# A change to a kernel

A Trainium2 kernel in Tile for eight cores. Each change is traced through the code before it is run; then its result is given, and at the end why.

## The inputs

From the reference program:

~~~python
kernel_name = 'mk_rec_standalone_d1_rec_r8_6b3016'
~~~

The reference program's inputs, by name, type and shape, before any split over the cores:

~~~text
r_x: bfloat16 [512, 40, 64]
L0_rec_Wq0: bfloat16 [128, 64]
L0_rec_Wk0: bfloat16 [128, 64]
L0_rec_Wv0: bfloat16 [128, 64]
L0_rec_Wr0: bfloat16 [128, 64]
L0_rec_lnw0: bfloat16 [128]
L0_rec_lnb0: bfloat16 [128]
L0_rec_Wq1: bfloat16 [128, 128]
L0_rec_Wk1: bfloat16 [128, 128]
L0_rec_Wv1: bfloat16 [128, 128]
L0_rec_Wr1: bfloat16 [128, 128]
L0_rec_lnw1: bfloat16 [128]
L0_rec_lnb1: bfloat16 [128]
L0_rec_Wq2: bfloat16 [128, 128]
L0_rec_Wk2: bfloat16 [128, 128]
L0_rec_Wv2: bfloat16 [128, 128]
L0_rec_Wr2: bfloat16 [128, 128]
L0_rec_lnw2: bfloat16 [128]
L0_rec_lnb2: bfloat16 [128]
L0_rec_Wf: bfloat16 [1, 5120]
L0_rec_bf: bfloat16 [1]
~~~

## The kernel

This version passes the check below. Parts that the changes do not touch are left out, as marked.

~~~python
import concourse.bass as bass
from concourse import mybir
FP = mybir.dt.float32
BF = mybir.dt.bfloat16
U32 = mybir.dt.uint32
AF = mybir.ActivationFunctionType
OP = mybir.AluOpType
ET = mybir.EngineType
P0 = "L0_rec_"
B, F, E = 64, 40, 64
CHUNKS = [4, 4, 4, 4, 4, 2]
FIRST = [sum(CHUNKS[:i]) for i in range(len(CHUNKS))]
NBLK = 22
EPS = 1e-5
def input_shard_spec():
    return {"r_x": (("core_a", "core_b", "hbm"), None, None)}
def kernel(tc, ins, outs):
# ... lines 18 to 20 left out
    xt = x[:, :, :].rearrange("b f i -> (b f) i")
    nchunk = len(CHUNKS)
    with (
# ... lines 24 to 26 left out
        tc.manual_schedule(engines={ET.PE, ET.DVE, ET.Activation, ET.Pool, ET.SP}),
    ):
        w0 = cp.tile([128, 4, E], BF, name="w0")
        wn = cp.tile([128, 2, 4, 128], BF, name="wn")
        lnrow = cp.tile([128, 128], BF, name="lnrow")
# ... lines 32 to 55 stand in the diff
        warm = cp.tile([128, 512], BF, name="warm")
        nc.vector.memset(warm[:].bitcast(U32), 0)
        identf = cp.tile([128, 128], FP, name="identf")
        nc.gpsimd.affine_select(
            out=identf[:], in_=onesf[:], pattern=[[1, 128]], compare_op=OP.is_equal,
            fill=0.0, base=0, channel_multiplier=-1,
        )
        banks = ps.tile([128, 8, 512], FP, name="banks")
        cur = []
        def bank(shape, dt=FP, i=0):
            v = banks[:, cur[i], :]
            if dt == BF:
                v = v.bitcast(BF)
            n = 1
            for d in shape[1:]:
                n *= d
            v = v[0 : shape[0], 0:n]
            if len(shape) == 3:
                v = v.rearrange("p (a b) -> p a b", b=shape[2])
# ... lines 75 to 81 stand in the diff
        mk0 = cp.tile([128, 3], FP, name="mk0")
# ... lines 83 to 91 stand in the diff
            vt.append(wp.tile([120, nb, 2, 65], BF, name=f"vt{c}"))
            ec.append(wp.tile([120, 2, nb * 40], BF, name=f"ec{c}"))
            Ex.append(wp.tile([120, 2 * n + 8], BF, name=f"Ex{c}"))
# ... lines 95 to 125 stand in the diff
        onesc = cp.tile([128, 1], BF, name="onesc")
# ... lines 127 to 149 stand in the diff
            nc.vector.memset(meanc[:], 1.0 / 128)
        lnf = cp.tile([128, 6], FP, name="lnf")
        lnb = cp.tile([128, 6], BF, name="lnb")
        def prep_ln_pe():
            pln = T["pln"] = bank([128, 128], BF)
            nc.tensor.transpose(pln[:], lnrow[:], ident[:])
        def prep_ln_ev():
            nc.vector.tensor_copy(out=lnf[:], in_=T["pln"][:, 0:6])
            nc.vector.tensor_copy(out=lnb[:], in_=T["pln"][:, 0:6])
        def prep_w_pe(l):
# ... lines 160 to 173 stand in the diff
            pb = T["pb", l] = bank([128, 2], FP)
            wr = T["wr", l]
            bcol = lnb[:, 2 * l - 1 : 2 * l]
            nc.tensor.matmul(pb[:, 0:1], wr[:, 0, :], bcol, start=True, stop=True)
            nc.tensor.matmul(pb[:, 1:2], wr[:, 2, :], bcol, start=True, stop=False)
            nc.tensor.matmul(pb[:, 1:2], wr[:, 3, :], bcol, start=False, stop=True)
        def prep_bias(l):
            nc.vector.tensor_scalar(out=W[l][1][:], in0=T["pb", l][:, 0:1], scalar1=0.125, scalar2=None, op0=OP.mult)
            nc.vector.tensor_copy(out=W[l][2][:], in_=T["pb", l][:, 1:2])
        def prep_f_pe():
# ... lines 184 to 196 stand in the diff
            nc.vector.tensor_copy(out=G[:], in_=T["pg"][:, 0:F])
            ks = cp.tile([1, 1], FP, name="ks")
            nc.vector.tensor_reduce(out=ks[:], in_=T["pg"][0:1, F : 2 * F], axis=mybir.AxisListType.X, op=OP.add)
            nb_ = cp.tile([1, 1], FP, name="nb_")
            nc.vector.tensor_scalar(out=nb_[:], in0=ks[:], scalar1=bfs[:], scalar2=-1.0, op0=OP.add, op1=OP.mult)
            W[3] = [G, nb_]
        Drs = cp.tile([120, NBLK], FP, name="Drs")
        RL = cp.tile([120, 3, 2 * NBLK], FP, name="RL")
        W = {
            l: [cp.tile([128, 4, 128], BF, name=f"WT{l}"), cp.tile([128, 1], FP, name=f"bq{l}"), cp.tile([128, 1], FP, name=f"br{l}")]
# ... lines 207 to 227 stand in the diff
            nc.tensor.matmul(pk[:], W[l][0][:, 1, :], hT[c][:, 0:n], start=True, stop=True)
# ... lines 229 to 237 stand in the diff
            else:
# ... lines 239 to 245 stand in the diff
            if eng == "Act":
                nc.scalar.activation(dst, s, AF.Identity)
            elif eng == "DVE":
                nc.vector.tensor_copy(out=dst, in_=s)
            else:
                nc.gpsimd.tensor_scalar(out=dst, in0=s, scalar1=1.0, scalar2=1.0, op0=OP.mult, op1=OP.mult)
        def A_v(eng, l, c):
            nb, bpb, bs, n, M = geo(c)
            dst = vt[c][0:bs, :, :, 0:64]
            s = T["pv", c][0:bs].rearrange("p n (h d) -> p n h d", h=2)
            if eng == "Act":
                nc.scalar.activation(dst, s, AF.Identity)
            else:
                nc.vector.tensor_copy(out=dst, in_=s)
        def B_pe(l, c):
# ... lines 261 to 266 stand in the diff
                        r = slice(64 * hh, 64 * hh + 64)
                        o = (i * bpb + b) * bs
                        nc.tensor.matmul(
                            S[hh][0:M, i * 40 : i * 40 + 40],
                            kx[c][r, o : o + M],
                            qT[c][r, i * bs + b * 40 : i * bs + b * 40 + 40],
                            start=(b == 0), stop=(b == bpb - 1),
                        )
        def B_exp(eng, l, c):
            nb, bpb, bs, n, M = geo(c)
            nc.scalar.activation(ec[c][:], T["S", c][0:bs, :, 0 : nb * 40], AF.Exp)
        def B_ex(b, eng, l, c):
            nb, bpb, bs, n, M = geo(c)
# ... lines 280 to 286 left out
        def C_pe(l, c):
            nb, bpb, bs, n, M = geo(c)
            if nb == 4:
                O = T["O", c] = banks[:, cur[0] : cur[0] + 2, 0 : nb * 65].rearrange("p h (n d) -> p h n d", d=65)
            else:
# ... lines 292 to 298 stand in the diff
        def rl_of(l, c):
            nb, bpb, bs, n, M = geo(c)
            return RL[:, l, 2 * FIRST[c] : 2 * FIRST[c] + 2 * nb].rearrange("p (h n) -> p h n", h=2)
        def C_rl(eng, l, c):
            nb, bpb, bs, n, M = geo(c)
            nc.vector.reciprocal(out=rl_of(l, c), in_=T["O", c][0:bs, :, :, 64])
        def C_tmp(eng, l, c):
            nb, bpb, bs, n, M = geo(c)
            nc.vector.tensor_tensor(
                out=tmp[c][:].rearrange("p n (h d) -> p h n d", h=2), in0=T["O", c][0:bs, :, :, 0:64],
                in1=rl_of(l, c).unsqueeze(3).broadcast_to([bs, 2, nb, 64]), op=OP.mult,
            )
# ... lines 311 to 323 stand in the diff
                if l == 0:
                    nc.vector.tensor_scalar(out=yT[c][:, 0:n], in0=T["py", c][:], scalar1=0.0, scalar2=None, op0=OP.max)
                else:
                    nc.vector.tensor_scalar(out=yT[c][:, 0:n], in0=T["py", c][:], scalar1=W[l][2][:], scalar2=0.0, op0=OP.add, op1=OP.max)
            elif l == 0:
                nc.scalar.activation(yT[c][:, 0:n], T["py", c][:], AF.Relu)
            else:
                nc.scalar.activation(yT[c][:, 0:n], T["py", c][:], AF.Relu, bias=W[l][2][:])
        def D_sq(eng, l, c):
            nb, bpb, bs, n, M = geo(c)
# ... lines 334 to 338 left out
        def D_yg(eng, l, c):
            nb, bpb, bs, n, M = geo(c)
# ... lines 341 to 346 left out
        def E_pe(l, c):
            nb, bpb, bs, n, M = geo(c)
            st = T["st", c] = bank([128, nb, 3], FP)
# ... lines 350 to 356 left out
        def E_m2(eng, l, c):
            nb, bpb, bs, n, M = geo(c)
            m2 = T["m2", c] = wp.tile([bs, nb], FP, tag=f"m2{c}", name=f"m2{l}_{c}")
            nc.scalar.activation(m2[:], T["st", c][0:bs, :, 0], AF.Square)
        def E_var(eng, l, c):
            nb, bpb, bs, n, M = geo(c)
            var = T["var", c] = wp.tile([bs, nb], FP, tag=f"var{c}", name=f"var{l}_{c}")
            nc.vector.tensor_tensor(out=var[:], in0=T["st", c][0:bs, :, 1], in1=T["m2", c][:], op=OP.subtract)
# ... lines 365 to 371 stand in the diff
            nc.scalar.activation(ln[:], T["ve", c][:], AF.Ln)
        def E_rs(eng, l, c):
            nb, bpb, bs, n, M = geo(c)
            r = T["rs", c] = wp.tile([bs, nb], FP if l == 2 else BF, tag=f"rs{c}_{l // 2}", name=f"rs{l}_{c}")
            nc.scalar.activation(r[:], T["ln", c][:], AF.Exp, scale=-0.5)
        def F_pbc(l, c):
            nb, bpb, bs, n, M = geo(c)
# ... lines 379 to 383 left out
                )
        def F_h(eng, l, c):
            nb, bpb, bs, n, M = geo(c)
            nc.vector.tensor_tensor(out=hT[c][:, 0:n], in0=yT[c][:, 0:n], in1=T["pbc", c][:], op=OP.mult)
# ... lines 388 to 394 stand in the diff
        flag = cp.tile([1, 1], mybir.dt.int32, name="flag")
        def guard_clamp(eng, l, n):
            e = nc.gpsimd if eng == "Pool" else nc.vector
            e.tensor_scalar(out=clam[:, l : l + n], in0=RL[:, l : l + n], scalar1=1e-30, scalar2=1e30, op0=OP.max, op1=OP.min)
        def guard_eq(eng, l, n):
# ... lines 400 to 404 left out
        def guard_pe():
            T["ok"] = bank([1, 2], FP)
            nc.tensor.matmul(T["ok"], onesf[0:120, 0:1], okc[:], start=True, stop=True)
        def guard_flag():
            s1 = cp.tile([1, 1], FP, name="oksum")
            nc.vector.tensor_reduce(out=s1[:], in_=T["ok"], axis=mybir.AxisListType.X, op=OP.add)
            nc.vector.tensor_scalar(out=flag[:], in0=s1[:], scalar1=120.0 * 6 * NBLK - 0.5, scalar2=None, op0=OP.is_lt)
        ops = []
        def op(fn, eng, deps=(), prio=0.0, alloc=None, frees=(), ready=0.0):
# ... lines 414 to 452 stand in the diff
            for c in range(nchunk):
                nb, bpb, bs, n, M = geo(c)
                P = l * nchunk + c
                k = n / 360
                u = (l, c)
                def S(fn):
                    return lambda fn=fn, l=l, c=c: fn(l, c)
                def V(fn):
                    return lambda e, fn=fn, l=l, c=c: fn(e, l, c)
                hin = X["h", l - 1, c]
                wd = WD[l]
                bias = 93 if l else 0
                aq = op(S(A_pq), {"PE": 20 + n * PEC}, [hin, *wd], P, "g")
# ... lines 466 to 474 stand in the diff
                be = op(V(B_exp), {"Act": 50 + nb * 80 * 0.84}, [bp], P, frees=[bp])
                bx = [
                    op(lambda e, l=l, c=c, b=b: B_ex(b, e, l, c), {"Pool": 230 + nb * 80 * 0.84, "DVE": 125 + nb * 80 * 0.27}, [be], P)
                    for b in range(bpb)
# ... lines 479 to 482 left out
                ct = op(V(C_tmp), {"DVE": 70 + nb * 128 * 1.04}, [cr], P, frees=[cp_])
                dp = op(S(D_pe), {"PE": 20 + 2 * n * PEC}, [ct], P, "g")
                dr = op(V(D_relu), {"Act": 50 + n * 0.84 + bias, "DVE": 65 + n * 1.04 + (60 if l else 0)}, [dp], P, frees=[dp])
                ds = op(V(D_sq), {"DVE": 68 + n * 0.52, "Act": 93 + n * 0.84, "Pool": 230 + n * 2.3}, [dr], P)
                dg = op(V(D_yg), {"DVE": 68 + n * 0.52, "Pool": 230 + n * 2.3}, [dr, *WD[3]], P) if l == 2 else None
# ... lines 488 to 501 stand in the diff
        g4 = op(lambda e: guard_eq(e, 2, 1), {"DVE": 115}, [g3], 3 * nchunk)
        g5 = op(lambda: guard_pe(), {"PE": 60}, [g2, g4], 3 * nchunk, "g")
        op(lambda e: guard_flag(), {"DVE": 130}, [g5], 3 * nchunk, frees=[g5])
        def schedule():
            slots = [0.0] * 8
            slot = {}
            free = {"PE": 0.0, "DVE": 0.0, "Act": 0.0, "Pool": 0.0}
            fin, start, where, ready = {}, {}, {}, {}
            left = [len(o["deps"]) for o in ops]
            users = [[] for _ in ops]
            for i, o in enumerate(ops):
                for d in o["deps"]:
# ... lines 514 to 520 stand in the diff
                    return min((max(slots[k], slots[k + 1]), k) for k in range(7))
                return min((slots[k], k) for k in range(8))
            for i in range(len(ops)):
                if left[i] == 0:
                    enter(i)
            while avail:
                best = None
                for i in avail:
                    o = ops[i]
                    r = ready[i]
                    if o["alloc"]:
# ... lines 532 to 538 stand in the diff
                st, _, i, e = best
                o = ops[i]
                avail.discard(i)
                start[i], where[i] = st, e
                fin[i] = st + o["eng"][e] * (1.6 if e == "PE" and st < 3400 else 1)
# ... lines 544 to 557 left out
        start, fin, where, slot = schedule()
# ... lines 559 to 567 left out
        def slow_path(mine):
            def sl(k, shape, dt=FP):
                cur[:] = [k]
                return bank(shape, dt)
            xb = cp.tile([F, 2, E], BF, name="s_x")
            hb = cp.tile([128, F], BF, name="s_h")
            qb = cp.tile([128, F], BF, name="s_q")
# ... lines 575 to 595 left out
            with tc.For_i(0, B, 1) as b:
                for d in range(2):
                    nc.sync.dma_start(out=xb[:, d, :], in_=x[bass.ds(b, 1), :, :].rearrange("b f i -> (b f) i"))
                px = sl(0, [128, F], BF)
                nc.tensor.transpose(px, xb[:].rearrange("p d i -> p (d i)"), ident[0:F, 0:F])
# ... lines 601 to 609 stand in the diff
                        pk = sl(2, [128, F])
# ... lines 611 to 617 stand in the diff
                        r = slice(64 * h, 64 * h + 64)
                        nc.tensor.matmul(banks[0:F, 4 + h, 0:F], qb[r, :], kb[r, :], start=True, stop=True)
                    S2 = banks[0:F, 4:6, 0:F]
                    nc.vector.tensor_reduce(out=mx[:], in_=S2, axis=mybir.AxisListType.X, op=OP.max)
                    nc.vector.tensor_tensor(out=Pe[:], in0=S2, in1=mx[:].unsqueeze(2).broadcast_to([F, 2, F]), op=OP.subtract)
# ... lines 623 to 625 left out
                    nc.vector.tensor_tensor(out=Pn[:], in0=Pe[:], in1=li[:].unsqueeze(2).broadcast_to([F, 2, F]), op=OP.mult)
                    pt = sl(6, [F, 2, F], BF)
                    for h in range(2):
                        nc.tensor.transpose(pt[:, h, :], Pn[:, h, :], ident[0:F, 0:F])
                    nc.vector.tensor_copy(out=Pt[:], in_=pt)
# ... lines 631 to 637 stand in the diff
                        nc.scalar.activation(yb[:], py, AF.Relu, bias=W[l][2][:])
                    nc.vector.tensor_tensor(out=y2[:], in0=yb[:], in1=yb[:], op=OP.mult)
                    st = sl(1, [F, 3])
                    nc.tensor.matmul(st[:, 0:1], yb[:], meanc[:], start=True, stop=True)
                    nc.tensor.matmul(st[:, 1:2], y2[:], meanc[:], start=True, stop=True)
# ... lines 643 to 651 left out
                    else:
                        nc.scalar.activation(rf[:], lg[:], AF.Exp, scale=-0.5)
                        nc.vector.tensor_tensor(out=yG[:], in0=yb[:], in1=W[3][0][:], op=OP.mult)
                        nc.tensor.matmul(st[:, 2:3], yG[:], onesc[:], start=True, stop=True)
                        nc.vector.tensor_tensor(out=dd[:], in0=st[:, 2:3], in1=rf[:], op=OP.mult)
                        pz1 = sl(2, [1, 1])
                        nc.tensor.matmul(pz1, onesf[0:F, 0:1], dd[:], start=True, stop=True)
                        nc.scalar.activation(e0[:], pz1, AF.Exp, scale=-1.0, bias=W[3][1][:])
# ... lines 660 to 679 stand in the diff
        every = cp.tile([1, 8, B], BF, name="every")
        with tc.collective(replica_groups=[list(range(8))], shared_outs=[every[:]], sems=1) as cc:
            (recv,) = cc.sems
            inc = cc.remote_dma_broadcast_einops(every[:], mine[:], remote_sem=recv, repeat="R p f -> S p R f")
            cc.wait_inc(recv, inc, acquire=[every[:]])
        nc.sync.dma_start(out=out[:, :].rearrange("n o -> o n"), in_=every[:].rearrange("p r f -> p (r f)"))
~~~

## The check

Each version is built for the chip and then run in the instruction-level simulator with its race detector on. The run must end, and the outputs must be finite and agree with the reference within bounds. A version can fail by a data race, a semaphore race, a deadlock, NaN or inf, wrong values, a read of memory that it has not written, or a refusal by the build. The simulator fills memory that was never written with NaN and refuses most reads of bytes that still belong to an earlier tile. Tile gives a tile its slot at its first write; tiles of one tag take their slots in the order in which the code first writes them, while other ready work may be reordered; a deadlock over slots is found when the kernel is built.

## Change 1, to the kernel above

~~~diff
--- before.py
+++ after.py
@@ -32,24 +32,30 @@
         wf = cp.tile([F, 128], BF, name="wf")
         bfs = cp.tile([1, 1], BF, name="bfs")
         xa = [wp.tile([120, nb, E], BF, name=f"xa{c}") for c, nb in enumerate(CHUNKS)]
-        rows = [(40 * (B - 3 * FIRST[c]) // nb if c == nchunk - 1 else 120) for c, nb in enumerate(CHUNKS)]
         nc.vector.memset(xa[-1][:].bitcast(U32), 0)
-        def xdma(eng, c):
-            nb = CHUNKS[c]
+        def xdma(c):
             t0 = FIRST[c] * 120
-            eng.dma_start(out=xa[c][0 : rows[c]], in_=xt[t0 : t0 + rows[c] * nb, :].rearrange("(p k) i -> p k i", k=nb))
-        xdma(nc.sync, 0)
+            full = min(CHUNKS[c], (B * F - t0) // 120)
+            nc.sync.dma_start(out=xa[c][:, 0:full, :], in_=xt[t0 : t0 + full * 120, :].rearrange("(k p) i -> p k i", p=120))
+            t0 += full * 120
+            if full < CHUNKS[c]:
+                nc.sync.dma_start(out=xa[c][0 : B * F - t0, full, :], in_=xt[t0 : B * F, :])
+        def wdma(l):
+            for i, n in enumerate("qkvr"):
+                nc.sync.dma_start(out=wn[:, l - 1, i, :], in_=ins[f"{P0}W{n}{l}"][:, :])
         nc.scalar.dma_start(out=w0[:, 0, :], in_=ins[f"{P0}Wq0"][:, :])
+        xdma(0)
         nc.scalar.dma_start(out=w0[:, 1, :], in_=ins[f"{P0}Wk0"][:, :])
         nc.sync.dma_start(out=w0[:, 2, :], in_=ins[f"{P0}Wv0"][:, :])
         nc.sync.dma_start(out=w0[:, 3, :], in_=ins[f"{P0}Wr0"][:, :])
-        for c in range(1, nchunk):
-            xdma(nc.sync, c)
-        for i, n in enumerate("qkvr"):
-            nc.sync.dma_start(out=wn[:, 0, i, :], in_=ins[f"{P0}W{n}1"][:, :])
-        XREADY = [2300 + (1130 + 565 * c if c else 0) for c in range(nchunk)]
-        WREADY = {1: 6000 + 565 * nchunk, 2: 12000 + 565 * nchunk}
-        LNREADY = 9500 + 565 * nchunk
+        xdma(1)
+        xdma(2)
+        wdma(1)
+        for c in range(3, nchunk):
+            xdma(c)
+        XREADY = [2400, 4100, 4700, 7600, 8200, 9300, 9900, 10500][: nchunk]
+        WREADY = {1: 7000, 2: 15500}
+        LNREADY = 13000
         nc.scalar.preload_act_table_set("natural_log_exp_and_others")
         onesf = cp.tile([128, 128], FP, name="onesf")
         nc.vector.memset(onesf[:], 1.0)
@@ -75,7 +81,7 @@
             elif len(shape) == 4:
                 v = v.rearrange("p (a b c) -> p a b c", b=shape[2], c=shape[3])
             return v
-        for i in range(5):
+        for i in range(4):
             nc.tensor.matmul(banks[:, 7, :], warm[:, 0:128], warm[:], start=True, stop=True)
         ident = cp.tile([128, 128], BF, name="ident")
         nc.vector.tensor_copy(out=ident[:], in_=identf[:])
@@ -83,9 +89,10 @@
         nc.gpsimd.affine_select(out=mk0[:], in_=onesf[:, 0:3], pattern=[[-40, 3]], compare_op=OP.is_ge, fill=0.0, base=0, channel_multiplier=1)
         mask = cp.tile([128, 3], FP, name="mask")
         nc.gpsimd.affine_select(out=mask[:], in_=mk0[:], pattern=[[40, 3]], compare_op=OP.is_ge, fill=0.0, base=39, channel_multiplier=-1)
-        kx, qT, hT, vt, ec, Ex, tmp, yT, sq = ([] for _ in range(9))
+        xh, kx, qT, hT, vt, ec, Ex, tmp, yT, sq = ([] for _ in range(10))
         for c, nb in enumerate(CHUNKS):
             n = nb * 120
+            xh.append(wp.tile([128, n // 2 + 8], BF, name=f"xh{c}"))
             kx.append(wp.tile([128, 3 * n + 8], BF, name=f"kx{c}"))
             qT.append(wp.tile([128, n], BF, name=f"qT{c}"))
             hT.append(wp.tile([128, n + 8], BF, name=f"hT{c}"))
@@ -95,31 +102,27 @@
             tmp.append(wp.tile([120, nb, 128], BF, name=f"tmp{c}"))
             yT.append(wp.tile([128, n + 8], BF, name=f"yT{c}"))
             sq.append(wp.tile([128, n + 8], BF, name=f"sq{c}"))
-        W0T = cp.tile([128, 2, 128], BF, name="W0T")
-        L0 = cp.tile([128, 128], BF, name="L0")
-        def init_chunk(c, eng):
-            eng.memset(kx[c][:].bitcast(U32), 0)
-            eng.memset(vt[c][:, :, :, 64:65], 1.0)
-        def init_small(c, eng):
+        L0 = cp.tile([128, 2, 128], BF, name="L0")
+        W0T = cp.tile([128, 2, 2, 128], BF, name="W0T")
+        def init_kx(c, eng, h):
+            n = CHUNKS[c] * 180
+            eng.memset(kx[c][:, h * n : h * n + n + 8].bitcast(U32), 0)
+        nc.vector.memset(L0[:].bitcast(U32), 0)
+        nc.vector.memset(W0T[:].bitcast(U32), 0)
+        for c in range(nchunk):
+            init_kx(c, nc.gpsimd, 0)
+            nc.gpsimd.memset(vt[c][:, :, :, 64:65], 1.0)
             n = CHUNKS[c] * 120
-            eng.memset(hT[c][:, n:].bitcast(U32), 0)
-            eng.memset(Ex[c][:, 2 * n :].bitcast(U32), 0)
-            eng.memset(yT[c][:, n:].bitcast(U32), 0)
-            eng.memset(sq[c][:, n:].bitcast(U32), 0)
-        nc.vector.memset(W0T[64:128].bitcast(U32), 0)
-        nc.vector.memset(L0[64:128].bitcast(U32), 0)
-        init_chunk(0, nc.gpsimd)
-        init_chunk(1, nc.gpsimd)
-        for c in range(nchunk):
-            init_small(c, nc.vector)
-        nc.gpsimd.memset(lnrow[:].bitcast(U32), 0)
-        for c in range(2, nchunk):
-            init_chunk(c, nc.gpsimd)
+            nc.vector.memset(xh[c][:, n // 2 :].bitcast(U32), 0)
+            nc.vector.memset(hT[c][:, n:].bitcast(U32), 0)
+            nc.vector.memset(Ex[c][:, 2 * n :].bitcast(U32), 0)
+            nc.vector.memset(yT[c][:, n:].bitcast(U32), 0)
+            nc.vector.memset(sq[c][:, n:].bitcast(U32), 0)
+        nc.vector.memset(lnrow[:].bitcast(U32), 0)
         for l in range(3):
             nc.sync.dma_start(out=lnrow[2 * l : 2 * l + 1, :], in_=ins[f"{P0}lnw{l}"][:].rearrange("(o d) -> o d", o=1))
             nc.sync.dma_start(out=lnrow[2 * l + 1 : 2 * l + 2, :], in_=ins[f"{P0}lnb{l}"][:].rearrange("(o d) -> o d", o=1))
-        for i, n in enumerate("qkvr"):
-            nc.sync.dma_start(out=wn[:, 1, i, :], in_=ins[f"{P0}W{n}2"][:, :])
+        wdma(2)
         nc.sync.dma_start(out=wf[:], in_=ins[f"{P0}Wf"][:, :].rearrange("o (f d) -> (o f) d", d=128))
         nc.sync.dma_start(out=bfs[:], in_=ins[f"{P0}bf"][:].rearrange("(o d) -> o d", o=1))
         cen = cp.tile([128, 128], BF, name="cen")
@@ -127,23 +130,29 @@
         meanc = cp.tile([128, 1], BF, name="meanc")
         T = {}
         def prep0_pl():
-            pl = T["pl"] = [bank([64, 64], FP, h) for h in range(2)]
+            pl = T["pl"] = banks[:, cur[0] : cur[0] + 2, 0:64]
             for h in range(2):
-                nc.tensor.matmul(pl[h], w0[64 * h : 64 * h + 64, 0, :], w0[64 * h : 64 * h + 64, 1, :], start=True, stop=True)
+                w = w0[64 * h : 64 * h + 64]
+                for t in range(2):
+                    nc.tensor.matmul(pl[64 * t : 64 * t + 64, h, :], w[:, 0, :], w[:, 1, :], start=True, stop=True)
         def cpy(eng, dst, src):
             if eng == "Act":
                 nc.scalar.activation(dst, src, AF.Identity)
             else:
                 nc.vector.tensor_copy(out=dst, in_=src)
         def prep0_pl_ev(eng):
-            for h in range(2):
-                cpy(eng, L0[0:64, 64 * h : 64 * h + 64], T["pl"][h])
+            for t in range(2):
+                r = slice(64 * t, 64 * t + 64)
+                cpy(eng, L0[r, :, r], T["pl"][r])
         def prep0_pw():
-            pt = T["pw0"] = bank([64, 2, 128], BF)
+            pt = T["pw0"] = bank([128, 2, 128], BF)
             for i in range(2):
-                nc.tensor.transpose(pt[:, i, :], w0[:, 2 + i, :], ident[:])
+                for t in range(2):
+                    nc.tensor.transpose(pt[64 * t : 64 * t + 64, i, :], w0[:, 2 + i, :], ident[:])
         def prep0_pw_ev(eng):
-            cpy(eng, W0T[0:64], T["pw0"][:])
+            for t in range(2):
+                r = slice(64 * t, 64 * t + 64)
+                cpy(eng, W0T[r, :, t, :], T["pw0"][r])
         def prep_const():
             nc.vector.tensor_scalar(out=cen[:], in0=identf[:], scalar1=-1.0 / 128, scalar2=None, op0=OP.add)
             nc.vector.memset(onesc[:], 1.0)
@@ -160,14 +169,15 @@
             pw = T["pw", l] = bank([128, 4, 128], BF)
             for i in range(4):
                 nc.tensor.transpose(pw[:, i, :], wn[:, l - 1, i, :], ident[:])
-        def prep_wl(l):
-            wl = T["wl", l] = cp.tile([128, 4, 128], BF, name=f"wl{l}")
-            nc.vector.tensor_scalar(out=wl[:], in0=T["pw", l][:], scalar1=lnf[:, 2 * l - 2 : 2 * l - 1], scalar2=None, op0=OP.mult)
-            wr = T["wr", l] = cp.tile([128, 4, 128], BF, name=f"wr{l}")
-            nc.vector.tensor_copy(out=wr[:], in_=T["pw", l][:])
+        cw = {l: cp.tile([128, 128], BF, name=f"cw{l}") for l in (1, 2, 3)}
+        def prep_cw(eng, l):
+            nc.gpsimd.tensor_scalar(out=cw[l][:], in0=cen[:], scalar1=lnf[:, 2 * l - 2 : 2 * l - 1], scalar2=1.0, op0=OP.mult, op1=OP.mult)
+        def prep_wr(eng, l):
+            T["wr", l] = cp.tile([128, 4, 128], BF, name=f"wr{l}")
+            cpy(eng, T["wr", l][:], T["pw", l])
         def prep_wc(l):
             pc = T["pc", l] = bank([128, 4, 128], FP)
-            nc.tensor.matmul(pc[:], cen[:], T["wl", l][:], start=True, stop=True)
+            nc.tensor.matmul(pc, cw[l][:], T["wr", l][:], start=True, stop=True)
         def prep_wt(eng, l):
             cpy(eng, W[l][0][:], T["pc", l][:])
         def prep_pb(l):
@@ -184,13 +194,11 @@
             pf = T["pf"] = bank([128, F], BF)
             nc.tensor.transpose(pf[:], wf[:], ident[0:F, 0:F])
         def prep_f_ev():
-            gl = T["gl"] = cp.tile([128, F], BF, name="gl")
-            nc.vector.tensor_scalar(out=gl[:], in0=T["pf"][:], scalar1=lnf[:, 4:5], scalar2=None, op0=OP.mult)
             wfT = T["wfT"] = cp.tile([128, F], BF, name="wfT")
             nc.vector.tensor_copy(out=wfT[:], in_=T["pf"][:])
         def prep_f_pg():
             pg = T["pg"] = bank([128, 2 * F], FP)
-            nc.tensor.matmul(pg[:, 0:F], cen[:], T["gl"][:], start=True, stop=True)
+            nc.tensor.matmul(pg[:, 0:F], cw[3][:], T["wfT"][:], start=True, stop=True)
             nc.tensor.matmul(pg[0:1, F : 2 * F], lnb[:, 5:6], T["wfT"][:], start=True, stop=True)
         def prep_f_G():
             G = cp.tile([128, F], BF, name="G")
@@ -207,21 +215,26 @@
             for l in (1, 2)
         }
         def xt_pe(c):
-            nb = CHUNKS[c]
-            px = T["px", c] = bank([128, nb, 120], BF)
-            for k in range(nb):
-                for d in range(2):
-                    nc.tensor.transpose(px[64 * d : 64 * d + 64, k, :], xa[c][:, k, :], ident[0:120, 0:120])
+            nh = CHUNKS[c] // 2
+            px = T["px", c] = bank([128, nh, 120], BF)
+            for i in range(nh):
+                nc.tensor.transpose(px[:, i, :], xa[c][:, 2 * i : 2 * i + 2, :].rearrange("p t i -> p (t i)"), ident[0:120, 0:120])
         def xt_ev(eng, c):
-            nb = CHUNKS[c]
-            cpy(eng, hT[c][:, 0 : 120 * nb].rearrange("q (p k) -> q k p", k=nb), T["px", c])
+            nh = CHUNKS[c] // 2
+            cpy(eng, xh[c][:, 0 : nh * 120].rearrange("p (i q) -> p i q", i=nh), T["px", c])
+        def zero_kx(eng, c):
+            init_kx(c, nc.gpsimd, 1)
         def geo(c):
             nb = CHUNKS[c]
             return nb, 3, 120, nb * 120, 128
         def A_pq(l, c):
             nb, bpb, bs, n, M = geo(c)
             pq = T["pq", c] = bank([128, n], FP)
-            nc.tensor.matmul(pq[:], L0[:] if l == 0 else W[l][0][:, 0, :], hT[c][:, 0:n], start=True, stop=True)
+            if l == 0:
+                for h in range(2):
+                    nc.tensor.matmul(pq[:, h * n // 2 : (h + 1) * n // 2], L0[:, h, :], xh[c][:, 0 : n // 2], start=True, stop=True)
+            else:
+                nc.tensor.matmul(pq[:], W[l][0][:, 0, :], hT[c][:, 0:n], start=True, stop=True)
         def A_pk(l, c):
             nb, bpb, bs, n, M = geo(c)
             pk = T["pk", c] = bank([128, n], FP)
@@ -229,9 +242,15 @@
         def A_pv(l, c):
             nb, bpb, bs, n, M = geo(c)
             pv = T["pv", c] = bank([128, nb, 128], FP)
-            wv = W0T[:, 0, :] if l == 0 else W[l][0][:, 2, :]
-            for i in range(nb):
-                nc.tensor.matmul(pv[0:M, i, :], hT[c][:, i * bs : i * bs + M], wv, start=True, stop=True)
+            if l == 0:
+                for i in range(nb // 2):
+                    nc.tensor.matmul(
+                        pv.rearrange("p (t i) d -> p i t d", t=2)[:, i], xh[c][:, i * bs : i * bs + M], W0T[:, 0, :, :],
+                        start=True, stop=True,
+                    )
+            else:
+                for i in range(nb):
+                    nc.tensor.matmul(pv[0:M, i, :], hT[c][:, i * bs : i * bs + M], W[l][0][:, 2, :], start=True, stop=True)
         def A_q(eng, l, c):
             if l == 0:
                 nc.scalar.activation(qT[c][:], T["pq", c][:], AF.Identity, scale=0.125)
@@ -239,7 +258,9 @@
                 nc.scalar.activation(qT[c][:], T["pq", c][:], AF.Identity, bias=W[l][1][:], scale=0.125)
         def A_k(eng, l, c):
             nb, bpb, bs, n, M = geo(c)
-            src = hT[c][:, 0:n] if l == 0 else T["pk", c][:]
+            if l == 0:
+                nb, n = nb // 2, n // 2
+            src = xh[c][:, 0:n] if l == 0 else T["pk", c][:]
             full = kx[c][:, 0 : nb * bpb * bs]
             dst = bass.AP(full.tensor, full.offset, [list(full.ap[0]), [360, nb], [160, 3], [1, 40]])
             s = src.rearrange("p (n b j) -> p n b j", b=3, j=40)
@@ -261,6 +282,20 @@
             nb, bpb, bs, n, M = geo(c)
             S = [bank([128, 512], FP, hh) for hh in range(2)]
             T["S", c] = banks[:, cur[0] : cur[0] + 2, :]
+            if l == 0:
+                nh = nb // 2
+                for i in range(nh):
+                    for b in range(bpb):
+                        for t in range(2):
+                            r = slice(64 * t, 64 * t + 64)
+                            o = (i * bpb + b) * bs
+                            nc.tensor.matmul(
+                                S[t][0:M, 0 : nb * 40].rearrange("p (h q) -> p h q", h=2)[:, :, i * 40 : i * 40 + 40],
+                                kx[c][r, o : o + M],
+                                qT[c][r, :].rearrange("p (h q) -> p h q", h=2)[:, :, i * bs + b * 40 : i * bs + b * 40 + 40],
+                                start=(b == 0), stop=(b == bpb - 1),
+                            )
+                return
             for i in range(nb):
                 for b in range(bpb):
                     for hh in range(2):
@@ -292,7 +327,7 @@
                 O = T["O", c] = bank([128, 2, nb, 65], FP)
             for hh in range(2):
                 for i in range(nb):
-                    m = hh * nb + i
+                    m = hh * nb + i if l else i // (nb // 2) * nb + hh * (nb // 2) + i % (nb // 2)
                     nc.tensor.matmul(
                         O[0:M, hh, i, :], Ex[c][:, m * bs : m * bs + M], vt[c][0:bs, i, hh, :], start=True, stop=True,
                     )
@@ -311,13 +346,19 @@
         def D_pe(l, c):
             nb, bpb, bs, n, M = geo(c)
             py = T["py", c] = bank([128, n], FP)
-            wr = W0T[:, 1, :] if l == 0 else W[l][0][:, 3, :]
             for i in range(nb):
                 nc.tensor.matmul(
                     py[:, i * bs : i * bs + bs], tmp[c][:, i, :], ident[0:bs, 0:bs],
                     start=(i == 0), stop=False, skip_group_check=True,
                 )
-            nc.tensor.matmul(py[:], wr, hT[c][:, 0:n], start=False, stop=True, skip_group_check=True)
+            if l == 0:
+                for t in range(2):
+                    nc.tensor.matmul(
+                        py[:, t * n // 2 : (t + 1) * n // 2], W0T[:, 1, t, :], xh[c][:, 0 : n // 2],
+                        start=False, stop=True, skip_group_check=True,
+                    )
+            else:
+                nc.tensor.matmul(py[:], W[l][0][:, 3, :], hT[c][:, 0:n], start=False, stop=True, skip_group_check=True)
         def D_relu(eng, l, c):
             nb, bpb, bs, n, M = geo(c)
             if eng == "DVE":
@@ -365,7 +406,8 @@
         def E_ve(eng, l, c):
             nb, bpb, bs, n, M = geo(c)
             ve = T["ve", c] = wp.tile([bs, nb], FP, tag=f"ve{c}", name=f"ve{l}_{c}")
-            nc.vector.tensor_scalar(out=ve[:], in0=T["var", c][:], scalar1=0.0, scalar2=EPS, op0=OP.max, op1=OP.add)
+            e = nc.gpsimd if eng == "Pool" else nc.vector
+            e.tensor_scalar(out=ve[:], in0=T["var", c][:], scalar1=0.0, scalar2=EPS, op0=OP.max, op1=OP.add)
         def E_ln(eng, l, c):
             nb, bpb, bs, n, M = geo(c)
             ln = T["ln", c] = wp.tile([bs, nb], FP, tag=f"ln{c}", name=f"ln{l}_{c}")
@@ -388,7 +430,38 @@
         def F_d(eng, l, c):
             nb, bpb, bs, n, M = geo(c)
             k0 = FIRST[c]
-            nc.vector.tensor_tensor(out=Drs[0:bs, k0 : k0 + nb], in0=T["st", c][0:bs, :, 2], in1=T["rs", c][:], op=OP.mult)
+            nc.vector.tensor_tensor(
+                out=Drs[:, k0 : k0 + nb].rearrange("p (i t) -> p t i", t=2),
+                in0=T["st", c][0:bs, :, 2].rearrange("p (t i) -> p t i", t=2),
+                in1=T["rs", c][:].rearrange("p (t i) -> p t i", t=2), op=OP.mult,
+            )
+        mine = cp.tile([1, B], BF, name="mine")
+        def zspan(c0, c1):
+            k0, k1 = FIRST[c0], FIRST[c1 - 1] + CHUNKS[c1 - 1]
+            return k0, k1, 3 * k0, min(3 * k1, B)
+        def z_dm(eng, c0, c1):
+            k0, k1, b0, b1 = zspan(c0, c1)
+            dm = T["dm", c0] = cp.tile([120, k1 - k0, 3], FP, name=f"dm{c0}")
+            nc.vector.tensor_tensor(
+                out=dm[:], in0=Drs[:, k0:k1].unsqueeze(2).broadcast_to([120, k1 - k0, 3]),
+                in1=mask[0:120, :].unsqueeze(1).broadcast_to([120, k1 - k0, 3]), op=OP.mult,
+            )
+        def z_pe(c0, c1):
+            k0, k1, b0, b1 = zspan(c0, c1)
+            T["pz", c0] = bank([1, 3 * (k1 - k0)], FP)
+            nc.tensor.matmul(T["pz", c0], onesf[0:120, 0:1], T["dm", c0][:].rearrange("p n b -> p (n b)"), start=True, stop=True)
+        def z_ex(eng, c0, c1):
+            k0, k1, b0, b1 = zspan(c0, c1)
+            T["ex", c0] = cp.tile([1, b1 - b0], FP, name=f"ex{c0}")
+            nc.scalar.activation(T["ex", c0][:], T["pz", c0][:, 0 : b1 - b0], AF.Exp, scale=-1.0, bias=W[3][1][:])
+        def z_e1(eng, c0, c1):
+            k0, k1, b0, b1 = zspan(c0, c1)
+            T["e1", c0] = cp.tile([1, b1 - b0], FP, name=f"e1{c0}")
+            nc.vector.tensor_scalar(out=T["e1", c0][:], in0=T["ex", c0][:], scalar1=1.0, scalar2=None, op0=OP.add)
+        def z_rc(eng, c0, c1):
+            k0, k1, b0, b1 = zspan(c0, c1)
+            with nc.allow_low_precision(reason="the output is bfloat16"):
+                nc.vector.reciprocal(out=mine[:, b0:b1], in_=T["e1", c0][:])
         clam = cp.tile([120, 3, 2 * NBLK], FP, name="clam")
         eqs = cp.tile([120, 3, 2 * NBLK], FP, name="eqs")
         okc = cp.tile([120, 2], FP, name="okc")
@@ -414,39 +487,44 @@
             ops.append(dict(fn=fn, eng=eng, deps=[d for d in deps if d is not None], tag=stage_name(fn), prio=prio + SHIFT.get(stage_name(fn), 0), alloc=alloc, frees=list(frees), ready=ready))
             return len(ops) - 1
         RLS = [[], [], []]
+        FD = []
+        ZSPANS = [(0, nchunk - 2), (nchunk - 2, nchunk)]
         PEC = 1 / 2.0
-        SHIFT = {"guard_clamp": -0.15, "prep_ln_pe": 0.99, "D_sq": 0.15, "prep_ln_ev": 1.87, "prep0_pl": 0.13, "E_ln": -2.11, "prep_wc": -5.8, "prep_wl": 0.05, "D_relu": -2.58, "prep_f_G": -3.33, "prep0_pl_ev": 1.47, "C_rl": 0.4, "C_pe": 0.68, "guard_pe": -0.93, "xt_ev": 0.5, "D_pe": 0.52, "guard_eq": 2.47, "E_var": 0.95, "F_h": 1.93, "B_ex": -0.03, "prep0_pw": -2.38, "prep_w_pe": 1.05, "prep_bias": 0.08, "prep_wt": -2.64, "guard_flag": 0.38, "F_pbc": -13.15, "E_rs": -1.78, "E_m2": -3.49, "B_pe": 0.15, "F_d": 14.24, "xt_pe": 0.17, "prep_const": 1.28, "D_yg": 1.19, "prep0_pw_ev": -0.22, "prep_pb": -0.82, "prep_f_pg": -2.49, "prep_f_pe": 0.82, "prep_f_ev": -2.99, "E_ve": 0.94, "A_v": 0.4, "B_exp": 0.17, "A_pq": -0.22, "C_tmp": -0.97, "A_k": 0.46, "A_pk": 0.28, "E_pe": -1.72, "A_pv": 0.27, "A_q": 0.17}
-        PEN = {"*": {"Act": 1.13, "DVE": 10.97, "Pool": -0.9}, "D_sq": {"Act": 0.51, "DVE": 1.17, "Pool": 1.23}, "D_yg": {"Act": -0.9, "DVE": 0.63, "Pool": 2.5}, "A_v": {"Act": 1.09, "DVE": 1.04, "Pool": 2.87}, "B_ex": {"Act": 6.98, "DVE": 0.99, "Pool": -0.31}, "prep_wt": {"Act": 4.19, "DVE": 5.19, "Pool": -0.9}, "xt_ev": {"Act": 1.34, "DVE": 1.48, "Pool": 4.16}, "prep0_pl_ev": {"Act": 1.16, "DVE": 10.75, "Pool": 8.25}, "A_k": {"Act": 0.4, "DVE": 0.78, "Pool": -0.9}, "prep0_pw_ev": {"Act": 4.94, "DVE": 3.94, "Pool": 0.45}, "D_relu": {"Act": 1.09, "DVE": 1.39, "Pool": 10.01}}
+        LATENCY = {"PE": 190}
+        SHIFT = {"A_k": 2.28, "A_pk": 1.1, "A_pq": 0.46, "A_pv": 44.86, "A_q": -2.65, "A_v": 0.25, "B_ex": 7.38, "B_pe": -2.89, "C_pe": -1.73, "C_rl": -15.87, "C_tmp": -4.17, "D_pe": 9.74, "D_relu": 0.8, "D_sq": -4.51, "D_yg": -1.86, "E_ln": -3.22, "E_m2": -7.62, "E_pe": -0.24, "E_rs": 0.18, "E_var": -4.62, "E_ve": 4.68, "F_d": 8.4, "F_h": -1.74, "F_pbc": 0.74, "guard_clamp": -2.76, "guard_eq": 1.35, "guard_flag": 0.4, "guard_pe": -1.69, "prep0_pl": 0.31, "prep0_pl_ev": -0.26, "prep0_pw": -2.92, "prep0_pw_ev": -1.65, "prep_bias": -4.9, "prep_const": -1.73, "prep_cw": 2.15, "prep_f_G": -0.93, "prep_f_ev": 1.55, "prep_f_pe": 0.2, "prep_f_pg": -2.32, "prep_ln_ev": 0.51, "prep_ln_pe": 4.17, "prep_pb": 12.07, "prep_w_pe": -1.44, "prep_wc": -1.44, "prep_wr": 1.25, "prep_wt": -2.11, "xt_ev": -0.79, "xt_pe": 6.06, "z_dm": 12.38, "z_e1": 7.13, "z_ex": 1.96, "z_pe": -0.24, "z_rc": -0.3, "zero_kx": -2.64}
+        PEN = {"*": {"Act": 11.42, "DVE": 3.37, "Pool": -0.9, "SP": 30.78}, "A_k": {"Act": 6.83, "DVE": 5.62, "SP": 1.98, "Pool": 35.41}, "A_v": {"Act": 2.55, "DVE": 2.56, "SP": 48.22, "Pool": 30.86}, "B_ex": {"Act": 47.96, "DVE": -0.1, "SP": 20.48, "Pool": -0.9}, "D_relu": {"Act": 2.34, "DVE": 16.4, "Pool": 39.02, "SP": 26.6}, "D_sq": {"Act": 20.26, "DVE": 9.46, "Pool": 31.61, "SP": 6.8}, "D_yg": {"Act": 9.81, "DVE": 12.12, "SP": 6.43, "Pool": 13.08}, "E_ve": {"Act": 25.71, "DVE": 2.91, "SP": 9.19, "Pool": 1.54}, "prep0_pl_ev": {"Act": 32.28, "DVE": 8.1, "SP": 32.75, "Pool": 0.59}, "prep0_pw_ev": {"Act": 6.18, "DVE": 48.21, "Pool": 16.38, "SP": 17.08}, "prep_wr": {"Act": 7.15, "DVE": 48.52, "Pool": 32.23, "SP": 2.04}, "prep_wt": {"Act": -0.9, "DVE": 10.11, "Pool": 11.9, "SP": 37.28}, "xt_ev": {"Act": 34.28, "DVE": 17.44, "Pool": -0.9, "SP": 9.06}}
         def stage_name(fn):
             names = [d.__name__ for d in fn.__defaults__ or () if callable(d)] + [
-                n for n in fn.__code__.co_names if n == "B_ex" or n.startswith(("xt_", "prep", "guard"))
+                n for n in fn.__code__.co_names + fn.__code__.co_freevars if n == "B_ex" or n.startswith(("xt_", "prep", "guard", "zero_"))
             ]
             return names[0] if names else ""
         X = {}
         for c in range(nchunk):
             nb, bpb, bs, n, M = geo(c)
-            X["xt", c] = op(lambda c=c: xt_pe(c), {"PE": 60 + n * PEC}, prio=c - 1.5, alloc="g", ready=XREADY[c])
-            X["h", -1, c] = op(lambda e, c=c: xt_ev(e, c), {"Act": 50 + n * 0.84, "DVE": 65 + n * 1.04}, [X["xt", c]], prio=c - 1.5, frees=[X["xt", c]])
+            X["xt", c] = op(lambda c=c: xt_pe(c), {"PE": 40 + n / 2 * PEC}, prio=c - 1.5, alloc="g", ready=XREADY[c])
+            X["h", -1, c] = op(lambda e, c=c: xt_ev(e, c), {"Act": 50 + n * 0.42, "DVE": 65 + n * 0.52}, [X["xt", c]], prio=c - 1.5, frees=[X["xt", c]])
+        KZ = [op(lambda e, c=c: zero_kx(e, c), {"Pool": 28 + CHUNKS[c] * 75}, prio=1.0 + c, ready=5000) for c in range(nchunk)]
         p0 = [op(lambda: prep0_pl(), {"PE": 150}, prio=-2, alloc="S", ready=3500)]
-        p0.append(op(lambda e: prep0_pl_ev(e), {"Act": 160, "DVE": 200}, [p0[0]], prio=-2, frees=[p0[0]]))
+        p0.append(op(lambda e: prep0_pl_ev(e), {"Act": 320, "DVE": 400}, [p0[0]], prio=-2, frees=[p0[0]]))
         p0.append(op(lambda: prep0_pw(), {"PE": 150}, prio=-2, alloc="g", ready=4000))
-        p0.append(op(lambda e: prep0_pw_ev(e), {"Act": 264, "DVE": 330}, [p0[2]], prio=-2, frees=[p0[2]]))
+        p0.append(op(lambda e: prep0_pw_ev(e), {"Act": 530, "DVE": 660}, [p0[2]], prio=-2, frees=[p0[2]]))
         WD = {0: ([p0[1], p0[3]])}
         c0 = op(lambda e: prep_const(), {"DVE": 640}, prio=1, ready=5000)
         ln0 = op(lambda: prep_ln_pe(), {"PE": 80}, prio=3, alloc="g", ready=LNREADY)
         ln1 = op(lambda e: prep_ln_ev(), {"DVE": 150}, [ln0], prio=3, frees=[ln0])
+        CW = {l: op(lambda e, l=l: prep_cw(e, l), {"Pool": 340}, [ln1, c0], prio=3) for l in (1, 2, 3)}
         for l in (1, 2):
             pp = 2.0 + 4 * (l - 1)
-            a0 = op(lambda l=l: prep_w_pe(l), {"PE": 4 * 64}, [ln1], prio=pp, alloc="g", ready=WREADY[l])
-            a1 = op(lambda e, l=l: prep_wl(l), {"DVE": 660}, [a0, ln1], prio=pp, frees=[a0])
-            a2 = op(lambda l=l: prep_wc(l), {"PE": 260}, [a1, c0], prio=pp, alloc="g")
+            a0 = op(lambda l=l: prep_w_pe(l), {"PE": 4 * 64}, prio=pp, alloc="g", ready=WREADY[l])
+            a1 = op(lambda e, l=l: prep_wr(e, l), {"DVE": 598, "Act": 480}, [a0], prio=pp, frees=[a0])
+            a2 = op(lambda l=l: prep_wc(l), {"PE": 260}, [a1, CW[l]], prio=pp, alloc="g")
             a3 = op(lambda e, l=l: prep_wt(e, l), {"DVE": 598, "Act": 480}, [a2], prio=pp, frees=[a2])
-            a4 = op(lambda l=l: prep_pb(l), {"PE": 110}, [a1], prio=pp, alloc="g")
+            a4 = op(lambda l=l: prep_pb(l), {"PE": 110}, [a1, ln1], prio=pp, alloc="g")
             a5 = op(lambda e, l=l: prep_bias(l), {"DVE": 140}, [a4], prio=pp, frees=[a4])
             WD[l] = [a3, a5]
         f0 = op(lambda: prep_f_pe(), {"PE": 50}, [ln1], prio=10, alloc="g", ready=LNREADY)
-        f1 = op(lambda e: prep_f_ev(), {"DVE": 230}, [f0], prio=10, frees=[f0])
-        f2 = op(lambda: prep_f_pg(), {"PE": 60}, [f1, c0], prio=10, alloc="g")
+        f1 = op(lambda e: prep_f_ev(), {"DVE": 110}, [f0], prio=10, frees=[f0])
+        f2 = op(lambda: prep_f_pg(), {"PE": 60}, [f1, CW[3]], prio=10, alloc="g")
         f3 = op(lambda e: prep_f_G(), {"DVE": 350}, [f2], prio=10, frees=[f2])
         WD[3] = [f3]
         for l in range(3):
@@ -466,9 +544,9 @@
                 eq = op(V(A_q), {"Act": 50 + n * 0.84 + bias}, [aq], P, frees=[aq])
                 if l:
                     ak = op(S(A_pk), {"PE": 20 + n * PEC}, [hin, *wd], P, "g")
-                    ek = op(V(A_k), {"Act": 50 + n * 0.84, "DVE": 65 + n * 1.04}, [ak], P, frees=[ak])
+                    ek = op(V(A_k), {"Act": 50 + n * 0.84, "DVE": 65 + n * 1.04}, [ak, KZ[c]], P, frees=[ak])
                 else:
-                    ek = op(V(A_k), {"Pool": 230 + n * 0.84, "DVE": 70 + n * 0.52}, [hin], P)
+                    ek = op(V(A_k), {"Pool": 230 + n * 0.42, "DVE": 70 + n * 0.26}, [hin], P)
                 av = op(S(A_pv), {"PE": 20 + nb * 128 * PEC}, [hin, *wd], P + 0.1, "g")
                 ev = op(V(A_v), {"Act": 50 + nb * 128 * 0.84, "DVE": 65 + nb * 128 * 1.04}, [av], P + 0.1, frees=[av])
                 bp = op(S(B_pe), {"PE": 20 + nb * bpb * 2 * 13}, [eq, ek], P, "S")
@@ -488,14 +566,21 @@
                 ep = op(S(E_pe), {"PE": 20 + nb * (3 if l == 2 else 2) * 27}, [dr, ds, dg], P, "g")
                 em = op(V(E_m2), {"Act": 53}, [ep], P)
                 ew = op(V(E_var), {"DVE": 72}, [em], P, frees=([ep] if l < 2 else []))
-                ee = op(V(E_ve), {"DVE": 70}, [ew], P)
+                ee = op(V(E_ve), {"DVE": 70, "Pool": 235}, [ew], P)
                 el = op(V(E_ln), {"Act": 96}, [ee], P)
                 er = op(V(E_rs), {"Act": 96}, [el], P)
                 if l < 2:
                     fp = op(S(F_pbc), {"PE": 20 + n * PEC}, [er], P, "g")
                     X["h", l, c] = op(V(F_h), {"DVE": 65 + n * 1.04}, [fp], P, frees=[fp])
                 else:
-                    op(V(F_d), {"DVE": 70}, [er], P, frees=[ep])
+                    FD.append(op(V(F_d), {"DVE": 75}, [er], P, frees=[ep]))
+        for a, b in ZSPANS:
+            k = CHUNKS[a] * (b - a)
+            zd = op(lambda e, fn=z_dm, a=a, b=b: fn(e, a, b), {"DVE": 70 + 3 * k}, FD[a:b] + WD[3], 3 * nchunk)
+            zp = op(lambda fn=z_pe, a=a, b=b: fn(a, b), {"PE": 100 + 3 * k}, [zd], 3 * nchunk, "g")
+            zx = op(lambda e, fn=z_ex, a=a, b=b: fn(e, a, b), {"Act": 145 + 2.5 * k}, [zp], 3 * nchunk, frees=[zp])
+            z1 = op(lambda e, fn=z_e1, a=a, b=b: fn(e, a, b), {"DVE": 65 + 3 * k}, [zx], 3 * nchunk)
+            op(lambda e, fn=z_rc, a=a, b=b: fn(e, a, b), {"DVE": 65 + 25 * k}, [z1], 3 * nchunk)
         g1 = op(lambda e: guard_clamp(e, 0, 2), {"Pool": 350}, RLS[0] + RLS[1], 2.5 * nchunk)
         g2 = op(lambda e: guard_eq(e, 0, 2), {"DVE": 160}, [g1], 2.5 * nchunk)
         g3 = op(lambda e: guard_clamp(e, 2, 1), {"DVE": 115}, RLS[2], 3 * nchunk)
@@ -514,7 +599,7 @@
                     users[d].append(i)
             avail = set()
             def enter(i):
-                ready[i] = max([ops[i]["ready"]] + [fin[d] + (190 if where[d] == "PE" else 130) for d in ops[i]["deps"]])
+                ready[i] = max([ops[i]["ready"]] + [fin[d] + LATENCY.get(where[d], 130) for d in ops[i]["deps"]])
                 avail.add(i)
             def pick(kind):
                 if kind == "S":
@@ -532,7 +617,7 @@
                         r = max(r, pick(o["alloc"])[0] + 130)
                         if r > 1e17:
                             continue
-                    _, e = min((max(r, free[e]) + d * (1 + PEN.get(o["tag"], PEN["*"]).get(e, 0)), e) for e, d in o["eng"].items())
+                    _, e = min((max(r, free[e]) + LATENCY.get(e, 0) + d * (1 + PEN.get(o["tag"], PEN["*"]).get(e, 0)), e) for e, d in o["eng"].items())
                     cand = (max(r, free[e]), o["prio"], i, e)
                     if best is None or cand < best:
                         best = cand
@@ -601,9 +686,15 @@
                 nc.vector.tensor_copy(out=hb[:], in_=px)
                 for l in range(3):
                     pq = sl(1, [128, F])
-                    nc.tensor.matmul(pq, L0[:] if l == 0 else W[l][0][:, 0, :], hb[:], start=True, stop=True)
                     if l == 0:
-                        nc.scalar.activation(qb[:], pq, AF.Identity, scale=0.125)
+                        pq = sl(1, [128, 2, F])
+                        for h in range(2):
+                            r = slice(64 * h, 64 * h + 64)
+                            nc.tensor.matmul(pq[:, h, :], L0[:, h, :], hb[:], start=True, stop=True)
+                            nc.scalar.activation(qb[r, :], pq[r, h, :], AF.Identity, scale=0.125)
+                    else:
+                        nc.tensor.matmul(pq, W[l][0][:, 0, :], hb[:], start=True, stop=True)
+                    if l == 0:
                         nc.vector.tensor_copy(out=kb[:], in_=hb[:])
                     else:
                         nc.scalar.activation(qb[:], pq, AF.Identity, bias=W[l][1][:], scale=0.125)
@@ -611,7 +702,7 @@
                         nc.tensor.matmul(pk, W[l][0][:, 1, :], hb[:], start=True, stop=True)
                         nc.vector.tensor_copy(out=kb[:], in_=pk)
                     pv = sl(3, [F, 128])
-                    nc.tensor.matmul(pv, hb[:], W0T[:, 0, :] if l == 0 else W[l][0][:, 2, :], start=True, stop=True)
+                    nc.tensor.matmul(pv, hb[:], W0T[:, 0, 0, :] if l == 0 else W[l][0][:, 2, :], start=True, stop=True)
                     for h in range(2):
                         nc.vector.tensor_copy(out=vz[:, h, 64 * h : 64 * h + 64], in_=pv[:, 64 * h : 64 * h + 64])
                     for h in range(2):
@@ -631,7 +722,7 @@
                     py = sl(7, [128, F])
                     for h in range(2):
                         nc.tensor.matmul(py, vz[:, h, :], Pt[:, h, :], start=(h == 0), stop=False)
-                    nc.tensor.matmul(py, W0T[:, 1, :] if l == 0 else W[l][0][:, 3, :], hb[:], start=False, stop=True)
+                    nc.tensor.matmul(py, W0T[:, 1, 0, :] if l == 0 else W[l][0][:, 3, :], hb[:], start=False, stop=True)
                     if l == 0:
                         nc.scalar.activation(yb[:], py, AF.Relu)
                     else:
@@ -660,20 +751,6 @@
                         nc.vector.tensor_scalar(out=e2[:], in0=e0[:], scalar1=1.0, scalar2=None, op0=OP.add)
                         with nc.allow_low_precision(reason="the output is bfloat16"):
                             nc.vector.reciprocal(out=mine[:, bass.ds(b, 1)], in_=e2[:])
-        dm = cp.tile([120, NBLK, 3], FP, name="dm")
-        nc.vector.tensor_tensor(
-            out=dm[:], in0=Drs[:].unsqueeze(2).broadcast_to([120, NBLK, 3]),
-            in1=mask[0:120, :].unsqueeze(1).broadcast_to([120, NBLK, 3]), op=OP.mult,
-        )
-        pz = banks[0:1, 0, 0 : NBLK * 3]
-        nc.tensor.matmul(pz[:], onesf[0:120, 0:1], dm[:].rearrange("p n b -> p (n b)"), start=True, stop=True)
-        ex = cp.tile([1, B], FP, name="ex")
-        nc.scalar.activation(ex[:], pz[:, 0:B], AF.Exp, scale=-1.0, bias=W[3][1][:])
-        e1 = cp.tile([1, B], FP, name="e1")
-        nc.vector.tensor_scalar(out=e1[:], in0=ex[:], scalar1=1.0, scalar2=None, op0=OP.add)
-        mine = cp.tile([1, B], BF, name="mine")
-        with nc.allow_low_precision(reason="the output is bfloat16"):
-            nc.vector.reciprocal(out=mine[:], in_=e1[:])
         bad = nc.values_load(flag[0:1, 0:1], min_val=0, max_val=1)
         with tc.If(bad > 0):
             slow_path(mine)
~~~

### Trace

1. Hunks in order.
 - Loads: `xdma` lays out `xa[c]` as `(k p)`, with a tail DMA; `wdma`; ready constants.
 - Warm matmuls go from 5 to 4.
 - New `xh` tiles; `L0` becomes [128,2,128] and `W0T` [128,2,2,128]; memsets are regrouped, and only the first half of `kx` is cleared at the start.
 - `prep0_*` fill both 64-partition halves.
 - `prep_cw`/`prep_wr` replace `prep_wl`; `prep_f_*` use `cw[3]`.
 - `xt_pe`, `xt_ev`, `A_pq`, `A_pv`, `A_k`, `B_pe`, `C_pe`, `D_pe` get a layer-0 form; `zero_kx` is new.
 - `E_ve` may run on Pool; `F_d` permutes blocks; `z_*` ops replace the tail after the loop.
 - Op list: new weights, new `KZ`, `CW`, `FD`, `ZSPANS`; slow path adapted.

2. Loads. For c=0, t0=0, `full`=min(4, 2560//120=21)=4, so 480 rows land as p=120, k=4. For c=4, t0=1920, `full`=min(4, 640//120=5)=4. For c=5, t0=2400, `full`=min(2, 160//120)=1: 120 rows go to block 0, then `t0`=2520 and rows 2520..2559 fill `xa[5][0:40, 1, :]`. Rows 40..119 of block 1 keep the zeros of `nc.vector.memset(xa[-1]...)`, traced before the DMA. Every byte of `xa` is written, and 3 batches of 40 fill each block but the last.

3. `xh`. The transpose input is `xa[c][:, 2i:2i+2, :]` as [120,128], output [128,120]. Partition 64t+feature, column 120i+q thus holds block 2i+t. The PSUM bank holds 2*120 bf16, runs are even and 4-byte aligned. `xt_ev` writes columns 0..239, and the DVE memset writes 240..247. `A_pv` reads `i*bs : i*bs + M`, last 120..247. For c=5 it is 0..127 of 128. All written.

4. `L0`, `W0T`. `pl` takes two adjacent banks (`alloc="S"`); head h goes to bank h, t selects partitions 64t. Are two row tiles put in one bank? h selects both the row tile and the bank, so row tiles 0 and 64 write different banks; the two t writes share a row tile and use different quadrants. `cpy(eng, L0[r, :, r], T["pl"][r])` copies [64,2,64] onto a zeroed tile: block diagonal. `pw0` puts transposes at both partition halves, and `W0T[r, :, t, :]` receives [64,2,128], zeros elsewhere. `WD[0]` orders both evictions before use.

5. `A_pq` at layer 0: two matmuls fill columns 0..239 and 240..479 with `start=True`. The second clears the bank's bits, but the Trainium skill's PSUM page says `first_mm` clears bits and not data, and nothing accumulates later. Result: partition 64t+e, column h*240+120i+q.

6. `A_k`: nb becomes 2 and n 240, so the destination covers `kx` 0..719 with steps 360,160,1. Does `B_pe` read past cleared bytes? Its last o=(1*3+2)*120=600, read 600..727; `init_kx(c, ..., 0)` clears 0..727. For c=5 the last read is 240..367 and the clear is 0..367. `zero_kx` later clears 720..1447, overlapping 720..727, which layer 0 only reads as zeros; Tile orders the overlap. Layer 1's `A_k` depends on `KZ[c]`, so no late clear erases its keys. Closed, with even u32 counts and offsets.

7. `B_pe` at layer 0: for t=0, i=1, b=2, the output is S[0] columns {40..79, 120..159}; stationary `kx` rows 0..63, moving `qT` columns 120+80.. in each h half. Both are [.,2,40]. t=1 uses rows 64..127 and the other bank, so row tiles stay apart. Per bank, i=0 finishes b=0..2 before i=1's `start`, so clearing the bits loses nothing. All 160 columns are written before `B_exp`.

8. Order of Ex. ec flat index is t*160 + h*80 + i*40, so block m = t*4+h*2+i. The `B_ex` body is partly left out; `C_pe`'s old index hh*nb+i shows that 40-column groups keep their order. The new `m = i // 2 * 4 + hh * 2 + i % 2` at position i=3, hh=1 gives 4+2+1=7; position 3 is t=1, i'=1, h=1, also 7. For nb=2, i=1, hh=0: m=2; S gives t*2+h=2. Matches.

9. `A_pv` writes positions t*2+i through `rearrange("p (t i) d -> p i t d")[:, i]`, [128,2,128] from W0T's two t slices: the same position order. `D_pe` adds `W0T[:, 1, t, :]` times `xh` on columns t*240..; the ident matmuls have set all those bits, one `start` at i==0, so these add. Layers 1 and 2 run in position order on `hT`, whose columns `F_h` writes and whose pad DVE clears.

10. `F_d`: input position t*(nb/2)+i goes to Drs k0+2i+t, the true block. For c=5, positions 0,1 go to blocks 20,21. Both inputs use the same `(t i)` split.

11. Weights. `cw` is `cen` rows scaled by lnf, so `cw.T @ wr` sums cen[m,i]*ln[m]*W[m,j], the old product. Rounding moves from W times ln to cen times ln, of bf16 size. Pool reads `cen` and `lnf` from SBUF only. `prep_w_pe` loses `ln1`; it needs only `wn` and `ident`. `prep_pb` gains `ln1` for `lnb`; `prep_wc` gets `CW[l]`, which contains `ln1` and `c0`. `prep_f_pg` has `CW[3]` and `lnb` through f0.

12. Tail. Spans: chunks 0..3 give k 0..16, batches 0..47; chunks 4..5 give k 16..22, batches 48..63 (min(66,64)). `mine` is fully written. `z_dm` depends on `FD[a:b]` and `WD[3]`, so `W[3][1]` exists when `z_ex` is traced. `z_pe` takes a bank freed by `z_ex`.

13. Can the op scheduler run out of banks? Each holder is freed by evicting ops that allocate nothing, such as A_q, B_exp, C_tmp, D_relu, E_var or F_d, F_h, z_ex. `E_pe` allocates only after `D_yg`'s dependency is met. New priorities and `stage_name` change the order, the engine and the slot chosen, not the dependencies. The emission lines are left out; the dependencies added are complete for `T` entries, and one program order obeying them makes no cycle.

14. `E_ve` on Pool reads `var` and writes `ve`, both SBUF. Slow path: `hb` holds x in both halves, so `pq[r, h]` with r=64h is head h; `W0T[:, 0, 0, :]` uses the upper half with zeros below. ACT reading one quadrant while PE writes the next h in the same bank is serialized by Tile. Legal and equal in value.

15. Weighing: the riskiest access is layer 0's read of `kx` 720..727 beside the deferred clear, closed by `eng.memset(kx[c][:, h * n : h * n + n + 8]...)`. The block permutation is undone consistently in `C_pe` and `F_d`. No fault stands; the forecast is a pass, with residual risk in left-out lines and builder checks.

Verdict before the run: it passes the check (chance of passing: 87 in 100).

### Result

The version passed the check.

## Why change 1 passed

A near version read memory that it had not written, or went out of bounds:

~~~text
concourse.bass_interp.WorkerFailure: Worker process crashed during simulation: 1 (exit code 1), 2 (exit code 1), 3 (exit code 1), 4 (exit code 1), 5 (exit code 1), 6 (exit code 1), 7 (exit code 1), 8 (exit code 1)
Worker 1 raised RuntimeError: Attempt to read data for sbuf tensor lnb_273 (id: 89) accessed memory that's uninitialized
(The other workers' errors are in this exception's `raised`, and on stderr.)
~~~

From that version to this one:

~~~diff
--- before.py
+++ after.py
@@ -520,5 +520,5 @@
             a2 = op(lambda l=l: prep_wc(l), {"PE": 260}, [a1, CW[l]], prio=pp, alloc="g")
             a3 = op(lambda e, l=l: prep_wt(e, l), {"DVE": 598, "Act": 480}, [a2], prio=pp, frees=[a2])
-            a4 = op(lambda l=l: prep_pb(l), {"PE": 110}, [a1], prio=pp, alloc="g")
+            a4 = op(lambda l=l: prep_pb(l), {"PE": 110}, [a1, ln1], prio=pp, alloc="g")
             a5 = op(lambda e, l=l: prep_bias(l), {"DVE": 140}, [a4], prio=pp, frees=[a4])
             WD[l] = [a3, a5]
~~~

The easiest place to break was the bias preparation. The old `prep_wl` read `lnf`, so its op had to list `ln1`, and everything behind it, `prep_pb` included, came after `prep_ln_ev`. The change replaces it with `prep_wr`, which copies `T["pw", l]` and needs no layer-norm row; `a0` and `a1` no longer list `ln1`. Yet `prep_pb` still reads `lnb[:, 2 * l - 1 : 2 * l]`. Under `manual_schedule` the op list decides the order of the code, and `ln1` becomes possible only after `LNREADY = 13000`, while layer 1's weights are ready at `WREADY` 7000.

The line that keeps it right is `a4 = op(lambda l=l: prep_pb(l), {"PE": 110}, [a1, ln1], ...)`. The near version has `[a1]` there and differs in nothing else. Its run stopped with a read of `lnb_273` that was uninitialized: the matmul was placed before the `tensor_copy` that fills `lnb`. Likely this was layer 1's `prep_pb`; the message names the tensor, not the reader.

The rule comes from the code and the message: a read traced before its write gets no dependency that could make it wait. The other new readers of layer-norm data are covered: `CW` lists `ln1`, `prep_wc` lists `CW[l]`, and `prep_f_pg` follows `f0`, which lists `ln1`.

On a chip. No chip run of this version is shown, and a pass in the simulator leaves that open.

The trace in hindsight. Step 11 decided it: "`prep_pb` gains `ln1` for `lnb`" is the line the near version lacks. Step 15 names another place as riskiest, `kx` 720..727 beside the deferred clear; that overlap is real, but those bytes are already zero from the first clear.

Step 10 holds as recounted: for c=5, i=0 and t=0,1 give blocks 20 and 21.

One detail of step 14 is wrong: `pq[r, h, :]` spans 64 partitions, so ACT reads two quadrants and not one; its conclusion does not change. Steps 8 and 13 rested on left-out lines, the body of `B_ex` and the emission loop; the pass settles both for this run. Step 14's slow path is not shown to have run: it stands under `tc.If(bad > 0)`.

To carry over. When a change replaces an op that carried a dependency for the ops behind it, list every later reader of that data in the hand-made op list and check that each still reaches the writer through its own dependencies.
